# A change to a kernel

A Trainium2 kernel in raw Bass. Each change is traced through the code before it is run; then its result is given, and at the end why.

## The inputs

The reference program's inputs, by name, type and shape:

~~~text
L0_attn_x: float32 [8, 1024, 256]
L0_attn_W_dt: float32 [256, 256]
L0_attn_b_dt: float32 [256]
L0_attn_W_B: float32 [8, 256]
L0_attn_W_C: float32 [8, 256]
L0_attn_A_log: float32 [256, 8]
L0_attn_D_param: float32 [256]
L0_ffn_gate_w: float32 [15, 256]
L0_ffn_fc1_w: float32 [15, 512, 256]
L0_ffn_fc1_b: float32 [15, 512]
L0_ffn_geglu_mult: float32 [15, 256]
L0_ffn_fc2_w: float32 [15, 256, 256]
L0_ffn_fc2_b: float32 [15, 256]
L0_ffn_s_fc1_w: float32 [1024, 256]
L0_ffn_s_fc1_b: float32 [1024]
L0_ffn_s_geglu_mult: float32 [512]
L0_ffn_s_fc2_w: float32 [256, 512]
L0_ffn_s_fc2_b: float32 [256]
~~~

## The kernel

This version passes the check below. Parts that the changes do not touch are left out, as marked.

~~~python
from contextlib import ExitStack
import concourse.bass as bass
from concourse import mybir
F32 = mybir.dt.float32
I32 = mybir.dt.int32
U32 = mybir.dt.uint32
BF16 = mybir.dt.bfloat16
ALU = mybir.AluOpType
ACT = mybir.ActivationFunctionType
AX = mybir.AxisListType
ds = bass.ds
P = 128
EPS = 1e-5
DT_MID, DT_HALF = (0.1 + 0.001) / 2.0, (0.1 - 0.001) / 2.0
SHARP = 0.5
# ... lines 16 to 19 left out
SEG = 10
# ... lines 21 to 25 left out
def model_kernel(nc, x, W_dt_t, b_dt, W_bc_t, A_log, D_param, gate_t, fc1_t, fc1_b, mult_t, fc2_t,
                 fc2_b, s_fc1_t, s_fc1_b, s_mult, s_fc2_t, s_fc2_b, out):
    NB, T, D = x.shape
    N = A_log.shape[1]
    E, F = mult_t.shape[1], mult_t.shape[0]
    FS = s_mult.shape[0]
    TOK = NB * T
    TILES = TOK // P
# ... lines 34 to 55 left out
    with ExitStack() as ctx:
        def sb(name, shape, dt=F32):
            return ctx.enter_context(nc.sbuf_tensor(name, shape, dt))
        phase_sems = []
        phase_no = [0]
        def sem(name):
            phase_sems.append(nc.alloc_semaphore(f"{name}_of{phase_no[0]}"))
            return phase_sems[-1]
# ... lines 64 to 67 left out
        def wait(eng, signal, count):
            if not isinstance(count, int) or count > 0:
                eng.wait_ge(signal, count)
# ... lines 71 to 93 left out
        bank = ctx.enter_context(nc.psum_tensor("bank", [P, 8, 512], F32))
# ... lines 95 to 107 left out
        KS = FS // P
        GN = CH = GT * P
        LOGITS_AT = KD * E * 2 * F
        all_logits = arena_dt[:, LOGITS_AT:LOGITS_AT + TILES * (E + 1)].rearrange("p (i e) -> p i e", e=E + 1)
        with ExitStack() as part:
            def sb(name, shape, dt=F32):
                return part.enter_context(nc.sbuf_tensor(name, shape, dt))
            a_neg = sb("a_neg", [P, KD, N])
            c_tok = sb("c_tok", [P, TILES, N])
# ... lines 117 to 120 left out
            def first_stage(order, held):
# ... lines 122 to 124 left out
                def kept_at(j):
                    return ds(order[j] % (2 * held) * (GT * P), GT * P)
                weights_part = ExitStack()
                def sb(name, shape, dt=F32):
                    return weights_part.enter_context(nc.sbuf_tensor(f"{name}_in{held}", shape, dt))
# ... lines 130 to 135 left out
                def sb(name, shape, dt=F32):
                    return load_part.enter_context(nc.sbuf_tensor(f"{name}_in{held}", shape, dt))
# ... lines 138 to 148 left out
                parked = sems("parked")
# ... lines 150 to 161 left out
                with nc.Block() as block:
                    @block.sync
                    def _(sp):
# ... lines 165 to 170 left out
                        def load(g, c):
                            sp.dma_start(xin[c][:], group_rows(x_rows, order[g])).then_inc(x_loaded[c], 16)
                        for c in range(4):
                            load(c, c)
                        def store_bc(j, c):
                            sp.wait_ge(bc_kept, j + 1)
                            sp.dma_start(bc_rows[:, ds(order[j] * CH, CH)], bc[c][:]).then_inc(bc_sent[c], 16)
                        def park(j):
# ... lines 179 to 181 left out
                            at = kept_at(j)
                            sp.dma_start(x_parked[:, :, at], xs[:, :, at]).then_inc(parked[j % 2], 16)
                            sp.dma_start(dt_parked[:, :, at], dts[:, :, at]).then_inc(parked[j % 2], 16)
                        def step(it, c, g):
# ... lines 186 to 190 left out
                            sp.dma_start(group_rows(x_skip, order[g]), xin[c][:]).then_inc(skip_stored[c], 16)
# ... lines 192 to 253 left out
                    def _(dve):
# ... lines 255 to 281 left out
                        def keep_c(j):
                            dve.wait_ge(c_turned, j + 1)
                            dve.tensor_copy(c_tok[:, ds(order[j] * GT, GT), :],
# ... lines 285 to 307 left out
                    def _(pe):
                        pe.wait_ge(c_made, 10)
                        pe.wait_ge(c_loaded, 80)
                        def turn(g, s):
                            pe.wait_ge(xn_made, g + 1)
                            wait(pe, xT_written, g)
                            for k in range(KD):
                                for i in range(GT):
                                    last = pe.transpose(bank[:, 5 + k, i:GT * P:GT], xn[s][:, i, k * P:(k + 1) * P],
                                                        ident[:])
                            last.then_inc(xn_turned, 1)
# ... lines 319 to 338 left out
                        def step(it, c, g):
                            s = c % 2
                            turn(g, s)
# ... lines 342 to 351 left out
                    def _(act):
                        act.wait_ge(c_loaded, 80)
                        act.activation(a_neg[:], a_neg[:], ACT.Tanh, scale=SHARP / (A_HALF + 1e-8)).then_inc(c_a, 1)
                        act.wait_ge(c_a, 1)
                        act.activation(a_neg[:], a_neg[:], ACT.Exp, scale=A_HALF / SHARP).then_inc(c_a, 1)
# ... lines 357 to 360 left out
                        def normalise(g, c):
# ... lines 362 to 366 left out
                            for i in range(GT):
                                last = act.activation(xn[s][:, i, :], xin[c][:, i, :], ACT.Identity, bias=off[s][:, i:i + 1],
                                                      scale=rstd[s][:, i:i + 1])
                            last.then_inc(xn_made, 1)
                        def copy_xT(g):
# ... lines 372 to 374 left out
                            act.activation(xs[:, :, kept_at(g)], bank[:, 5:7, :], ACT.Copy).then_inc(xT_written, 1)
                        def logs(j, s):
# ... lines 377 to 379 left out
                            act.activation(bc[j % 4][:], bank[0:2 * N, 4, :], ACT.Copy).then_inc(bc_kept, 1)
# ... lines 381 to 383 left out
                            for e in range(KD):
                                last = act.activation(mag[s][:, e, :], bank[:, 2 * s + e, :], ACT.Abs, bias=bdt[:, e:e + 1])
                            last.then_inc(mag_made, 1)
                            act.wait_ge(mag_made, j + 1)
                            act.activation(mag[s][:], mag[s][:], ACT.Exp, scale=-1.0).then_inc(e_made, 1)
                            act.wait_ge(e_made, j + 1)
                            act.activation(mag[s][:], mag[s][:], ACT.Ln, bias=one_col[:, 0:1]).then_inc(l_made, 1)
# ... lines 391 to 399 left out
                        logs(GROUPS - 2, 0)
                        logs(GROUPS - 1, 1)
                load_part.close()
                end_phase()
                weights_part.close()
            first_stage(list(range(2 * KEEP, GROUPS)) + list(range(2 * KEEP)), KEEP)
            held = KEEP * T
            gT4 = arena_x[:, 0:KD * held].rearrange("p (k b t) -> p k b t", k=KD, b=KEEP)
            dtT4 = arena_dt[:, 0:KD * held].rearrange("p (k b t) -> p k b t", k=KD, b=KEEP)
            fast_part = ExitStack()
            def sb(name, shape, dt=F32):
                return fast_part.enter_context(nc.sbuf_tensor(name, shape, dt))
            TB = T // P
            TH = T // 2
            STATES = 3
            state = [sb(f"state{s}", [P, KD, T]) for s in range(STATES)]
            BUFS = 3
# ... lines 417 to 423 stand in the diff
            sgate = sb("sgate", [P, KD, E])
            sbx = sb("sbx", [P, 2 * KS])
            stats = sb("stats2", [P, GT, 6])
            meanvar = [sb(f"meanvar2_{s}", [P, GT, 2]) for s in range(2)]
            rstd = [sb(f"rstd2_{s}", [P, GT]) for s in range(2)]
            minus_mean = sb("minus_mean2", [P, GT])
            off = [sb(f"off2_{s}", [P, GT]) for s in range(2)]
            free_x, free_dt = [KD * held], [KD * held]
            def in_arena(arena, free, words):
                at = free[0]
                free[0] += words
                assert free[0] <= KD * TOK
                return arena[:, at:at + words]
            tanh_z = in_arena(arena_x, free_x, KD * T).rearrange("p (k t) -> p k t", k=KD)
            xnT = [in_arena(arena_x, free_x, KD * GN).rearrange("p (k t) -> p k t", k=KD) for _ in range(2)]
            xn2 = [in_arena(arena_x, free_x, GT * D).rearrange("p (i d) -> p i d", i=GT) for _ in range(2)]
            y_acc.append(in_arena(arena_dt, free_dt, TB * D).rearrange("p (t d) -> p t d", t=TB))
            sw1 = in_arena(arena_dt, free_dt, KD * 2 * FS).rearrange("p (k f) -> p k f", k=KD)
            HIDS = 3
            hid = [in_arena(arena_dt, free_dt, 2 * GN).rearrange("p (h t) -> p h t", h=2) for _ in range(HIDS)]
            assert free_dt[0] <= LOGITS_AT
# ... lines 445 to 460 stand in the diff
            batch_loaded = sems("batch_loaded", 2)
            s_loaded, pads_made = sem("s_loaded"), sem("pads_made")
            st_made, ag_made, ep_made, mean_turned, rs_made, off_made = [sem(n) for n in (
                "st_made", "ag_made", "ep_made", "mean_turned", "rs_made", "off_made")]
            xn2_made, xn2_turned, xnT_made, logits_done, logits_kept = [sem(n) for n in (
                "xn2_made", "xn2_turned", "xnT_made", "logits_done", "logits_kept")]
            gate_done, x_done, gate_kept, x_kept = [sem(n) for n in ("gate_done", "x_done", "gate_kept", "x_kept")]
            xn2_stored, hid_stored = sems("xn2_stored"), sems("hid_stored", HIDS)
            UNITS = NB * N
            EARLY_SLOTS = EARLY * KS
            MEASURED, ROOTED, NORMALISED, TURNED, COPIED, FIRST_SLOT = 10, 12, 11, 11, 12, 12
            def group_at(j, after):
                g = (j - after) // KS
                return [g] if (j - after) % KS == 0 and 0 <= g < EARLY else []
            def slot_at(j):
                q = j - FIRST_SLOT
                return [q] if 0 <= q < EARLY_SLOTS else []
            with nc.Block() as block:
                @block.scalar
                def _(act):
                    act.preload_act_table_set("exp_and_others")
                    def clamp_dt(b):
                        if b >= KEEP:
                            act.wait_ge(batch_loaded[b % 2], 32 * ((b - KEEP) // 2 + 1))
                        dt_b = dtT4[:, :, b % KEEP, :]
                        act.activation(dt_b, dt_b, ACT.Tanh, bias=tanh_bias[:, 0:1],
                                       scale=SHARP / (DT_HALF + 1e-8)).then_inc(dt_tanh, 1)
                    def make_dt(b):
                        act.wait_ge(dt_tanh, b + 1)
                        dt_b = dtT4[:, :, b % KEEP, :]
                        act.activation(dt_b, dt_b, ACT.Identity, bias=dt_mid[:, 0:1],
                                       scale=DT_HALF / SHARP).then_inc(dt_made, 1)
                    def tanhs(j):
                        b, n = j // N, j % N
                        if n == 0:
                            act.wait_ge(dt_made, b + 1)
                        wait(act, decay_made, 2 * j)
                        for k in range(KD):
                            last = act.activation(tanh_z[:, k, :], dtT4[:, k, b % KEEP, :], ACT.Tanh, scale=a_neg[:, k, n:n + 1])
                        last.then_inc(tanh_made, 1)
                    def exps(j, k):
# ... lines 502 to 517 stand in the diff
                        if n == 0:
                            wait(act, sq_summed, b - 1)
                            onto = sq[b % 2]
                        else:
                            before_last = (j - 2) // N * (N - 1) + (j - 2) % N
                            wait(act, sq_made, before_last)
                            onto = sq_one[j % 2]
                        act.activation(onto[:], state[j % STATES][:, :, 0:T:SEG], ACT.Square).then_inc(sq_taken, 1)
                    def keep_gate(q):
# ... lines 527 to 532 stand in the diff
                            wait(act, x_done, KS * (g - 1))
                            wait(act, logits_done, g - 1)
                        act.activation(xnT[g % 2][:, k, :], bank[:, SHARED, :], ACT.Copy).then_inc(xnT_made, 1)
                    clamp_dt(0)
                    make_dt(0)
                    tanhs(0)
                    exps(0, 0)
# ... lines 540 to 545 stand in the diff
                        for g in group_at(j, COPIED):
# ... lines 547 to 555 stand in the diff
                        for g in group_at(j, COPIED):
                            copy_xnT(g, 1)
                        if n == 3 and b + 1 < NB:
# ... lines 559 to 568 stand in the diff
                    def times_dt(b, k):
                        pool.wait_ge(dt_made, b + 1)
                        g_b = gT4[:, k, b % KEEP, :]
                        pool.tensor_tensor(g_b, g_b, dtT4[:, k, b % KEEP, :], ALU.mult).then_inc(g_made, 1)
                    def add_square(j):
                        b, n = j // N, j % N
                        pool.wait_ge(sq_taken, j + 1)
                        if n > 0:
                            wait(pool, sq_made, b * (N - 1) + n - 1)
                            pool.tensor_tensor(sq[b % 2][:], sq[b % 2][:], sq_one[j % 2][:], ALU.add).then_inc(sq_made, 1)
                    def rstds(g):
                        c = g % 2
                        pool.wait_ge(ag_made, g + 1)
                        wait(pool, xn2_made, g - 1)
                        pool.tensor_scalar(rstd[c][:], meanvar[c][:, :, 1], EPS, None, ALU.add).then_inc(ep_made, 1)
                        pool.wait_ge(ep_made, g + 1)
                        pool.tensor_scalar(minus_mean[:], meanvar[c][:, :, 0], -1.0, None, ALU.mult).then_inc(mean_turned, 1)
                        pool.tensor_tensor(rstd[c][:], rstd[c][:], minus_half[:].to_broadcast([P, GT]), ALU.pow)\
                            .then_inc(rs_made, 1)
                        pool.wait_ge(mean_turned, g + 1)
                        pool.wait_ge(rs_made, g + 1)
                        pool.tensor_tensor(off[c][:], minus_mean[:], rstd[c][:], ALU.mult).then_inc(off_made, 1)
                    def normalise(g):
                        pool.wait_ge(off_made, g + 1)
                        wait(pool, xn2_turned, KD * (g - 1))
                        wait(pool, xn2_stored[g % 2], 16 * (g // 2))
                        for i in range(GT):
# ... lines 596 to 609 stand in the diff
                        for hf in range(2):
                            here = slice(hf * TH, (hf + 1) * TH)
                            pool.wait_ge(b_loaded[j % BUFS], 16 * (j // BUFS + 1))
                            wait(pool, turned, BY_PE * (j - STATES) + (2 if hf == 0 else BY_PE))
                            wait(pool, sq_taken, j - STATES + 1)
                            if n == 0 and hf == 0:
                                pool.wait_ge(g_made, KD * (b + 1))
                            pool.tensor_tensor(
                                state[j % STATES][:, :, here], gT4[:, :, b % KEEP, here],
                                b_all[j % BUFS][:, here].unsqueeze(1).to_broadcast([P, KD, TH]), ALU.mult).then_inc(u_made, 1)
                        if j > 1:
# ... lines 621 to 647 stand in the diff
                                    bank[:, TURN + (BY_PE * j + q) % 2, i * D + k * P:i * D + (k + 1) * P],
                                    state[j % STATES][:, k, t // GT * CH + t % GT:(t // GT + 1) * CH:GT], ident[:])
                        last.then_inc(turned, 1)
                    def add_squares(b):
                        pe.wait_ge(sq_made, (N - 1) * (b + 1))
                        wait(pe, norms_checked, b)
                        wait(pe, xnT_made, KD * min(EARLY, 2 * b))
                        wait(pe, logits_kept, min(EARLY, 2 * b - 1))
                        for k in range(KD):
                            last = pe.matmul(norms_in_psum, ones[:], sq[b % 2][:, k, :], start=(k == 0), stop=(k == KD - 1))
                        last.then_inc(sq_summed, 1)
                    def fc1(q, h):
                        g, i = q // KS, q % KS
                        if h == 0:
                            pe.wait_ge(xnT_made, KD * (g + 1))
                            wait(pe, x_kept, q)
                        else:
                            pe.wait_ge(gate_kept, q + 1)
                        for k in range(KD):
                            last = pe.matmul(bank[:, FC, :], sw1[:, k, (FS, 0)[h] + i * P:(FS, 0)[h] + (i + 1) * P],
                                             xnT[g % 2][:, k, :], start=(k == 0), stop=(k == KD - 1))
                        last.then_inc((gate_done, x_done)[h], 1)
# ... lines 670 to 675 left out
                        last.then_inc(logits_done, 1)
                    def turn_xn2(g, k):
                        pe.wait_ge(xn2_made, g + 1)
                        wait(pe, xnT_made, KD * g + k)
                        wait(pe, logits_kept, g)
                        wait(pe, norms_checked, (KS * g + TURNED) // N)
                        for i in range(GT):
                            last = pe.transpose(bank[:, SHARED, i * P:(i + 1) * P], xn2[g % 2][:, i, k * P:(k + 1) * P], ident[:])
                        last.then_inc(xn2_turned, 1)
                    pe.wait_ge(s_loaded, 48)
                    for j in range(UNITS):
                        turn(j, 0)
                        turn(j, 1)
                        if j > 0 and j % N == 0:
                            add_squares(j // N - 1)
                        for q in slot_at(j):
                            fc1(q, 0)
                        for g in group_at(j, TURNED):
# ... lines 694 to 700 stand in the diff
                            fc1(q, 1)
                            if q % KS == 1:
                                logits(q // KS)
                    add_squares(NB - 1)
                @block.vector
                def _(dve):
                    dve.memset(in_bounds[:], 1.0).then_inc(bounds_clear, 1)
                    dve.wait_ge(bounds_clear, 1)
                    def check(b):
                        dve.wait_ge(sq_summed, b + 1)
                        dve.scalar_tensor_tensor(in_bounds[:], norms_in_psum, NORM2_SURE,
                                                 in_bounds[:], ALU.is_le, ALU.min).then_inc(norms_checked, 1)
                        dve.wait_ge(norms_checked, b + 1)
                    dve.wait_ge(dt_made, 1)
                    dve.tensor_tensor(gT4[:, 0, 0, :], gT4[:, 0, 0, :], dtT4[:, 0, 0, :], ALU.mult).then_inc(g_made, 1)
                    def scan(j, k):
                        dve.wait_ge(decay_made, 2 * j + k + 1)
                        dve.wait_ge(u_made, 2 * (j + 1))
                        h = state[j % STATES][:, k, :]
# ... lines 720 to 730 stand in the diff
                                c_tok[:, b * TB + t, n:n + 1], y_acc[b % ACCS][:, t, :], ALU.mult, ALU.add)
# ... lines 732 to 739 stand in the diff
                        wait(dve, off_made, g - 1)
# ... lines 741 to 752 stand in the diff
                        dve.tensor_copy(all_logits[:, g * GT:(g + 1) * GT, 0:E],
                                        bank[:, SHARED, 0:GT * (E + 1)].rearrange("p (i e) -> p i e", e=E + 1)[:, :, 0:E])\
                           .then_inc(logits_kept, 1)
                    for j in range(UNITS):
                        b, n = j // N, j % N
                        scan(j, 0)
                        if j > 0:
                            add_y(j - 1, 0)
# ... lines 761 to 779 stand in the diff
                    check(NB - 1)
                    dve.tensor_reduce(all_in[:], in_bounds[:], AX.X, ALU.min).then_inc(checked, 1)
                    dve.wait_ge(checked, 1)
                    dve.tensor_scalar(out_of_bounds[:], all_in[:], 0.5, None, ALU.is_lt).then_inc(checked, 1)
                    dve.wait_ge(checked, 2)
                @block.sync
                def _(sp):
                    def rows_of(t, b):
                        return t[b * T:(b + 1) * T, :].rearrange("(h p i) d -> p h i d", p=P, i=GT)
                    def halves(buf):
                        return buf[:].rearrange("p (h i) d -> p h i d", i=GT)
                    def load(b):
                        c = b % ACCS
                        wait(sp, acc_stored[c], 16 * (b // ACCS))
                        if b >= ACCS:
# ... lines 795 to 802 stand in the diff
                        wait(sp, u_made, 2 * (j - BUFS + 1))
                        sp.dma_start(b_all[j % BUFS][:], bc_rows[n, b * T:(b + 1) * T].partition_broadcast(P))\
                          .then_inc(b_loaded[j % BUFS], 16)
                    def load_batch(b):
                        c = b % KEEP
                        sp.wait_ge(scanned, 2 * N * (b - KEEP + 1))
                        wait(sp, batch_loaded[b % 2], 32 * ((b - KEEP) // 2))
                        sp.dma_start(gT4[:, :, c, :], x_parked[:, :, c * T:(c + 1) * T]).then_inc(batch_loaded[b % 2], 16)
                        sp.dma_start(dtT4[:, :, c, :], dt_parked[:, :, c * T:(c + 1) * T]).then_inc(batch_loaded[b % 2], 16)
                    def store_xn2(g):
                        sp.wait_ge(xn2_made, g + 1)
                        sp.dma_start(group_rows(x_norm, g), xn2[g % 2]).then_inc(xn2_stored[g % 2], 16)
                    def store_hid(q):
                        sp.wait_ge(gate_kept, q + 1)
                        sp.wait_ge(x_kept, q + 1)
                        sp.dma_start(hid_rows[q], hid[q % HIDS]).then_inc(hid_stored[q % HIDS], 16)
                    for j in range(BUFS):
                        load_b(j)
# ... lines 821 to 825 left out
                    with nc.allow_non_contiguous_dma(reason="small constants, once"):
                        sp.dma_start(sbx[:], s_fc1_b.rearrange("(k p) -> p k", p=P)).then_inc(s_loaded, 16)
                    LATER = 5
                    for j in range(BUFS, UNITS + FIRST_SLOT + 2 + LATER + KS):
                        if j < UNITS:
# ... lines 831 to 835 left out
                        if j >= 2 * N and (j - 2 * N) % N == LATER and j // N - 2 + ACCS < NB:
                            load(j // N - 2 + ACCS)
                        for g in group_at(j - LATER, NORMALISED + 1):
                            store_xn2(g)
                        for q in slot_at(j - LATER - 1):
                            store_hid(q)
                    for c in range(ACCS):
                        sp.wait_ge(acc_stored[c], 16 * len(range(c, NB, ACCS)))
                    for c in range(2):
                        sp.wait_ge(xn2_stored[c], 16 * len(range(c, EARLY, 2)))
                    for c in range(HIDS):
                        sp.wait_ge(hid_stored[c], 16 * len(range(c, EARLY_SLOTS, HIDS)))
# ... lines 848 to 850 left out
            with nc.If(rescaled > 0):
# ... lines 852 to 856 left out
                with nc.Block() as block:
                    @block.scalar
                    def _(act):
                        act.preload_act_table_set("exp_and_others")
                        for b in range(NB):
                            dt_b = dtT4[:, :, b, :]
                            act.activation(dt_b, dt_b, ACT.Tanh, bias=tanh_bias[:, 0:1],
                                           scale=SHARP / (DT_HALF + 1e-8)).then_inc(whole_tanh, 1)
                            act.wait_ge(whole_tanh, b + 1)
                            act.activation(dt_b, dt_b, ACT.Identity, bias=dt_mid[:, 0:1],
                                           scale=DT_HALF / SHARP).then_inc(whole_dt, 1)
# ... lines 868 to 875 left out
                def sb(name, shape, dt=F32):
                    return scan_part.enter_context(nc.sbuf_tensor(name, shape, dt))
# ... lines 878 to 888 left out
                scale = sb("scale", [P, NB])
# ... lines 890 to 907 left out
                with nc.Block() as block:
# ... lines 909 to 932 left out
                    def _(act):
                        act.preload_act_table_set("exp_and_others")
                        def body(it, s, seg, L):
# ... lines 936 to 939 left out
                            act.activation(z, z, ACT.Exp, scale=DA_HALF / SHARP).then_inc(dA_made[s], 1)
# ... lines 941 to 967 left out
                    def _(dve):
# ... lines 969 to 972 left out
                        def body(it, s, seg, L):
                            at = ds(seg * SEG, L)
                            uu, cc = rows(u, L), rows(hc, L)
                            dve.wait_ge(b_spread, seg + 1)
                            for k in range(KD):
                                for half_no in range(2):
                                    n0 = half_no * HN
                                    last = dve.tensor_tensor(
                                        uu[:, k, n0:n0 + HN], gT[:, k, :, at].unsqueeze(1).to_broadcast([P, HN, NB, L]),
# ... lines 982 to 1003 left out
                            dve.reciprocal(scale[:], norm[:]).then_inc(inv_made, 1)
                            dve.wait_ge(inv_made, seg + 1)
                            dve.tensor_scalar(scale[:], scale[:], NORM_MAX, 1.0, ALU.mult, ALU.min).then_inc(scale_made, 1)
                            dve.wait_ge(scale_made, seg + 1)
                            dve.tensor_tensor(u3[:, :, :, 0], grid(h0), scale[:].unsqueeze(1).to_broadcast([P, R, NB]),
# ... lines 1009 to 1024 left out
                            for k in range(KD):
                                last = dve.tensor_reduce(gT[:, k, :, at], cc[:, k].rearrange("p n b t -> p b t n"), AX.X,
# ... lines 1027 to 1033 left out
                def sb(name, shape, dt=F32):
                    return turn_part.enter_context(nc.sbuf_tensor(name, shape, dt))
# ... lines 1036 to 1040 left out
                with nc.Block() as block:
# ... lines 1042 to 1051 left out
                    def _(act):
                        def body(i):
                            wait(act, y_turned, i)
                            act.activation(ycp[:], xT[:, :, ds(i * P, P)], ACT.Copy).then_inc(y_copied, 1)
# ... lines 1056 to 1076 left out
                def sb(name, shape, dt=F32):
                    return early_part.enter_context(nc.sbuf_tensor(name, shape, dt))
                sgate, sw1 = sb("egate", [P, KD, E]), sb("ew1", [P, KD, 2 * FS])
                sbx = sb("esbx", [P, 2 * KS])
                x2, xn2, xnT = sb("ex2", [P, GT, D]), sb("exn2", [P, GT, D]), sb("exnT", [P, KD, GN])
                hid = sb("ehid", [P, 2, GN])
                stats, meanvar, rstd = sb("estats", [P, GT, 6]), sb("emeanvar", [P, GT, 2]), sb("erstd", [P, GT])
                minus_mean, off = sb("eminus_mean", [P, GT]), sb("eoff", [P, GT])
                s_loaded, pads_made, x2_loaded, xn2_stored, hid_stored = [sem(n) for n in (
# ... lines 1086 to 1088 left out
                logits_done, logits_kept, gate_done, x_done, gate_kept, x_kept = [sem(n) for n in (
                    "elogits", "elogits_kept", "egate_done", "ex_done", "egate_kept", "ex_kept")]
                with nc.Block() as block:
                    @block.sync
                    def _(sp):
                        sp.dma_start(sgate[:], gate_t.rearrange("(k p) e -> p k e", p=P)).then_inc(s_loaded, 16)
                        sp.dma_start(sw1[:], s_fc1_t.rearrange("(k p) f -> p k f", p=P)).then_inc(s_loaded, 16)
                        with nc.allow_non_contiguous_dma(reason="small constants, once"):
                            sp.dma_start(sbx[:], s_fc1_b.rearrange("(k p) -> p k", p=P)).then_inc(s_loaded, 16)
                        for g in range(EARLY):
# ... lines 1099 to 1103 left out
                            for q in range(KS * g, KS * g + KS):
                                sp.wait_ge(gate_kept, q + 1)
                                sp.wait_ge(x_kept, q + 1)
                                sp.dma_start(hid_rows[q], hid[:]).then_inc(hid_stored, 16)
                                sp.wait_ge(hid_stored, 16 * (q + 1))
# ... lines 1109 to 1122 left out
                    def _(dve):
                        dve.wait_ge(s_loaded, 48)
                        for g in range(EARLY):
# ... lines 1126 to 1138 left out
                            for q in range(KS * g, KS * g + KS):
                                i = q % KS
                                dve.wait_ge(x_done, q + 1)
                                wait(dve, hid_stored, 16 * q)
                                dve.tensor_scalar(hid[:, 1, :], bank[:, 1, :], sbx[:, i:i + 1], None, ALU.add).then_inc(x_kept, 1)
                    @block.scalar
                    def _(act):
                        for g in range(EARLY):
# ... lines 1147 to 1149 left out
                            for i in range(GT):
                                last = act.activation(xn2[:, i, :], x2[:, i, :], ACT.Identity, bias=off[:, i:i + 1],
                                                      scale=rstd[:, i:i + 1])
                            last.then_inc(xn2_made, 1)
                            act.wait_ge(xn2_turned, g + 1)
                            wait(act, x_done, KS * g)
                            wait(act, logits_done, g)
                            act.activation(xnT[:], bank[:, 4:6, :], ACT.Copy).then_inc(xnT_made, 1)
                            for q in range(KS * g, KS * g + KS):
                                act.wait_ge(gate_done, q + 1)
                                wait(act, hid_stored, 16 * q)
                                act.activation(hid[:, 0, :], bank[:, 0, :], ACT.Copy).then_inc(gate_kept, 1)
                    @block.tensor
                    def _(pe):
                        pe.wait_ge(s_loaded, 48)
                        for g in range(EARLY):
# ... lines 1166 to 1178 left out
                            for q in range(KS * g, KS * g + KS):
# ... lines 1180 to 1185 left out
                                wait(pe, x_kept, q)
# ... lines 1187 to 1189 left out
                                last.then_inc(x_done, 1)
                early_part.close()
                end_phase()
        with ExitStack() as part:
            def sb(name, shape, dt=F32):
                return part.enter_context(nc.sbuf_tensor(name, shape, dt))
# ... lines 1196 to 1203 left out
            def sb(name, shape, dt=F32):
                return route_part.enter_context(nc.sbuf_tensor(name, shape, dt))
# ... lines 1206 to 1214 left out
            HIDS = 4
            hid = [sb(f"hidr{c}", [P, 2, GN])[:, :, :] for c in range(HIDS - 1)]
            hid.append(arena_x[:, late + 5 * GD:late + 6 * GD].rearrange("p (h t) -> p h t", h=2))
# ... lines 1218 to 1231 left out
            def chosen_like(at):
                return arena_x[:, at:at + CHOSEN].rearrange("p (i k e) -> p i k e", i=GT, k=TOPK)
# ... lines 1234 to 1253 left out
            HK, COLS = GK // 2, E * RING_COLS
# ... lines 1255 to 1261 left out
            def in_b2(shape, parts=P, dt=F32):
                at, words = room[0], 1
# ... lines 1264 to 1267 left out
                return b2[0:parts, at:at + words]
# ... lines 1269 to 1282 left out
            def in_left(words, parts):
                at = left_at[0]
                left_at[0] += words
                assert left_at[0] <= KD * TOK
                return arena_x[0:parts, at:at + words]
# ... lines 1288 to 1299 left out
            hid_loaded, late_stored = sems("hid_loaded", HIDS), sems("late_stored")
# ... lines 1301 to 1309 left out
            gate_done, x_done, gate_kept, x_kept, gelu_made, glu_made, o_done, rows_in, acc_made = [
                sem(n) for n in ("gate_done", "x_done", "gate_kept", "x_kept", "gelu_made", "glu_made",
# ... lines 1312 to 1328 left out
            def ring_free(eng, q):
                p = q - HIDS
# ... lines 1331 to 1335 left out
            with nc.Block() as block:
                @block.sync
                def _(sp):
# ... lines 1339 to 1345 left out
                    def store_late(e):
                        sp.wait_ge(gate_kept, e + 1)
                        sp.wait_ge(x_kept, e + 1)
                        sp.dma_start(hid_rows[EARLY_SLOTS + e], late_hid[e % 2]).then_inc(late_stored[e % 2], 16)
                    def load_hid(q):
# ... lines 1351 to 1354 left out
                        sp.dma_start(hid[q % HIDS], hid_rows[q]).then_inc(hid_loaded[q % HIDS], 16)
# ... lines 1356 to 1446 left out
                def _(pe):
                    def turn(n):
                        pe.wait_ge(xn2_made, n + 1)
                        wait(pe, xnT_made, n)
                        for k in range(KD):
                            for i in range(GT):
                                last = pe.transpose(bank[:, 4 + k, i * P:(i + 1) * P], xn2[:, i, k * P:(k + 1) * P], ident[:])
                        last.then_inc(xn2_turned, 1)
# ... lines 1455 to 1491 left out
                    def fc1(e):
# ... lines 1493 to 1495 left out
                        for h, bank_no, done, kept in ((FS, 0, gate_done, gate_kept), (0, 1, x_done, x_kept)):
# ... lines 1497 to 1516 left out
                    for s in range(SLOTS_ALL):
                        for n in late_at(s, 1):
                            turn(n)
# ... lines 1520 to 1540 left out
                def _(act):
# ... lines 1542 to 1544 left out
                    def normalise(n):
# ... lines 1546 to 1548 left out
                        for i in range(GT):
                            last = act.activation(xn2[:, i, :], x2[n % 2][:, i, :], ACT.Identity,
                                                  bias=off[:, i:i + 1], scale=rstd[:, i:i + 1])
                        last.then_inc(xn2_made, 1)
                    def copy_xnT(n):
                        act.wait_ge(xn2_turned, n + 1)
                        wait(act, logits_done, n)
                        wait(act, x_done, KS * n)
                        act.activation(xnT[:], bank[:, 4:6, :], ACT.Copy).then_inc(xnT_made, 1)
                    def keep_fc1(e):
# ... lines 1559 to 1561 left out
                        act.activation(late_hid[e % 2][:, 0, :], bank[:, 0, :], ACT.Copy).then_inc(gate_kept, 1)
                        act.wait_ge(x_done, e + 1)
                        act.activation(late_hid[e % 2][:, 1, :], bank[:, 1, :], ACT.Identity, bias=sb1[:, i:i + 1])\
                           .then_inc(x_kept, 1)
                    def rows_into(j, p):
# ... lines 1567 to 1570 left out
                        act.activation(bank[:, (6, 2)[p], :].rearrange("p (i d) -> p i d", i=2),
                                       xm[j % 2][:, 2 * p:2 * p + 2, :], ACT.Copy).then_inc(rows_in, 1)
                    def one_hot(g, h):
# ... lines 1574 to 1577 left out
                        for m in range(HK):
                            last = act.activation(slot_hot[h][:, m, :], number[:, 0:P], ACT.Abs, scale=-1.0,
                                                  bias=slot_block[g % 4][:, 0, h * HK + m:h * HK + m + 1])
                        last.then_inc(distances, 1)
                        act.wait_ge(distances, 2 * g + h + 1)
                        for m in range(HK):
                            at = h * HK + m
                            last = act.activation(slot_hot[h][:, m, :], slot_hot[h][:, m, :], ACT.Relu,
                                                  scale=minus_no[g % 4][:, at:at + 1], bias=choice_no[g % 4][:, at:at + 1])
                        last.then_inc(slots_hot, 1)
                    def gelu(q):
                        i = q % KS
                        act.wait_ge(hid_loaded[q % HIDS], 16 * (q // HIDS + 1))
                        act.activation(hid[q % HIDS][:, 0, :], hid[q % HIDS][:, 0, :], ACT.Gelu,
                                       bias=sb1[:, KS + i:KS + i + 1]).then_inc(gelu_made, 1)
                    def load_b1(m):
                        at = ds(m * B1P, B1P)
                        act.dma_start(b1[:, at], b1_row[at].partition_broadcast(P)).then_inc(w_loaded, 16)
# ... lines 1596 to 1598 left out
                    for s in range(SLOTS_ALL):
# ... lines 1600 to 1619 left out
                        if 1 <= s <= W2N:
                            at = ds((s - 1) * W2P, W2P)
                            act.dma_start(w2[:, :, at], w2_rows[:, :, at]).then_inc(w2_loaded, 16)
                        if W2N < s < W2N + W1N:
                            at = ds((s - W2N - 1) * W1P, W1P)
                            act.dma_start(w1[:, :, at], w1_rows[:, :, at]).then_inc(w_loaded, 16)
# ... lines 1626 to 1641 left out
                    at = ds(last_w1, W1P)
                    act.dma_start(w1[:, :, at], w1_rows[:, :, at]).then_inc(late_loaded, 16)
# ... lines 1644 to 1647 left out
                def _(dve):
# ... lines 1649 to 1732 left out
                    def glu(q):
# ... lines 1734 to 1736 left out
                        dve.tensor_tensor(sglu[j % 2][:, i, :], hid[q % HIDS][:, 0, :], hid[q % HIDS][:, 1, :], ALU.mult)\
# ... lines 1738 to 1844 left out
            def sb(name, shape, dt=F32):
                return exp_part.enter_context(nc.sbuf_tensor(name, shape, dt))
# ... lines 1847 to 1850 left out
            hid = [sb(f"hid{s}", [P, 2 * F]) for s in range(2)]
# ... lines 1852 to 1872 left out
            with nc.Block() as block:
# ... lines 1874 to 1981 left out
                def _(act):
                    act.preload_act_table_set("gelu_and_others")
                    def xT_copy(c, j):
# ... lines 1985 to 1987 left out
                        act.activation(xgT[s][:], bank[:, s, 0:D].rearrange("p (k t) -> p k t", k=KD), ACT.Copy)\
                           .then_inc(xgT_made, 1)
                    def gelu(c, j):
# ... lines 1991 to 1993 left out
                        act.activation(act_g[s][:], hid[s][:, F:2 * F], ACT.Gelu).then_inc(gelu_made, 1)
# ... lines 1995 to 1997 left out
                    def step(it, c, j):
# ... lines 1999 to 2003 left out
                        act.activation(gluT[s][:], bank[:, 4 + s, 0:F].rearrange("p (k t) -> p k t", t=P), ACT.Copy)\
# ... lines 2005 to 2009 left out
                def _(dve):
# ... lines 2011 to 2016 left out
                    def add_bias(c, j):
# ... lines 2018 to 2021 left out
                        dve.tensor_tensor(hid[s][:], bank[:, 2 + s, :], b1[:, ds(e_no * (2 * F), 2 * F)],
                                          ALU.add).then_inc(hid_made, 1)
                    def gate_glu(c, j):
# ... lines 2025 to 2028 left out
                        dve.tensor_tensor(glu[s][:], hid[s][:, 0:F], act_g[s][:], ALU.mult).then_inc(glu_made, 1)
# ... lines 2030 to 2099 left out
~~~

## The check

Each version is built for the chip and then run in the instruction-level simulator with its race detector on. The run must end, and the outputs must be finite and agree with the reference within bounds. A version can fail by a data race, a semaphore race, a deadlock, NaN or inf, wrong values, a read of memory that it has not written, or a refusal by the build. The simulator fills memory that was never written with NaN and refuses most reads of bytes that still belong to an earlier tile.

## Change 1, to the kernel above

~~~diff
--- before.py
+++ after.py
@@ -417,7 +417,6 @@
             b_all = [sb(f"b_all{s}", [P, T]) for s in range(BUFS)]
             sq = [sb(f"state_sq{s}", [P, KD, NORMS]) for s in range(2)]
             sq_one = [sb(f"sq_one{s}", [P, KD, NORMS]) for s in range(2)]
-            scaled = [sb(f"scaled{s}", [P, 3 * D]) for s in range(2)]
             ACCS = 3
             y_acc = [sb(f"y_acc{s}", [P, TB, D]) for s in range(2)]
             all_in = sb("all_in", [P, 1])
@@ -445,16 +444,14 @@
             def decay(k):
                 return bank[:, 2 * k:2 * k + 2, :].rearrange("p b t -> p (b t)")
             TURN, FC, SHARED = 4, 6, 7
-            STEPS = ((0, 1), (2, 3), (4, 5), (6,), (7,))
-            ON_DVE, ON_ACT = (0, 1, 4), (2, 3)
-            BY_DVE, BY_ACT, BY_PE = len(ON_DVE), len(ON_ACT), len(STEPS)
+            STEPS = ((0, 1), (2, 3), (4, 5), (6, 7))
+            BY_PE = len(STEPS)
             norms_in_psum = bank[:, SHARED, 64:64 + NORMS]
             tanh_made, decay_made, u_made = sem("z_tanh"), sem("decay_made"), sem("u_made")
             b_loaded = sems("b_loaded", BUFS)
             scanned, turned, y_added, sq_made, sq_summed = (
                 sem("scanned"), sem("turned"), sem("y_added"), sem("sq_made"), sem("sq_summed"))
             sq_taken = sem("sq_taken")
-            y_scaled, scaled_in = sem("y_scaled"), sem("scaled_in")
             norms_checked, bounds_clear, checked = sem("norms_checked"), sem("bounds_clear"), sem("checked")
             acc_loaded, acc_stored = sems("acc_loaded", ACCS), sems("acc_stored", ACCS)
             dt_tanh, dt_made, g_made = sem("dt_tanh"), sem("dt_made"), sem("g_made")
@@ -502,16 +499,6 @@
                         act.wait_ge(tanh_made, j + 1)
                         wait(act, scanned, 2 * (j - 1) + k + 1)
                         act.activation(decay(k), tanh_z[:, k, :], ACT.Exp, scale=DA_HALF / SHARP).then_inc(decay_made, 1)
-                    def scale_y(j, q):
-                        b, n = j // N, j % N
-                        act.wait_ge(turned, BY_PE * j + q + 1)
-                        wait(act, scaled_in, 16 * (j - 1))
-                        for i, t in enumerate(STEPS[q]):
-                            at = (t - 4) * D
-                            last = act.activation(scaled[j % 2][:, at:at + D],
-                                                  bank[:, TURN + (BY_PE * j + q) % 2, i * D:(i + 1) * D], ACT.Copy,
-                                                  scale=c_tok[:, b * TB + t, n:n + 1])
-                        last.then_inc(y_scaled, 1)
                     def square(j):
                         b, n = j // N, j % N
                         act.wait_ge(scanned, 2 * (j + 1))
@@ -527,6 +514,11 @@
                         act.wait_ge(gate_done, q + 1)
                         wait(act, hid_stored[q % HIDS], 16 * (q // HIDS))
                         act.activation(hid[q % HIDS][:, 0, :], bank[:, FC, :], ACT.Copy).then_inc(gate_kept, 1)
+                    def keep_x(q):
+                        i = q % KS
+                        act.wait_ge(x_done, q + 1)
+                        act.activation(hid[q % HIDS][:, 1, :], bank[:, FC, :], ACT.Identity, bias=sbx[:, i:i + 1])\
+                           .then_inc(x_kept, 1)
                     def copy_xnT(g, k):
                         act.wait_ge(xn2_turned, KD * g + k + 1)
                         if k == 0:
@@ -540,6 +532,8 @@
                     exps(0, 1)
                     for j in range(UNITS):
                         b, n = j // N, j % N
+                        for q in slot_at(j - 2):
+                            keep_x(q)
                         if j + 1 < UNITS:
                             tanhs(j + 1)
                             exps(j + 1, 0)
@@ -547,9 +541,6 @@
                             copy_xnT(g, 0)
                         for q in slot_at(j - 1):
                             keep_gate(q)
-                        if j > 0:
-                            scale_y(j - 1, 2)
-                            scale_y(j - 1, 3)
                         if j + 1 < UNITS:
                             exps(j + 1, 1)
                         square(j)
@@ -559,10 +550,11 @@
                             clamp_dt(b + 1)
                         if n == 4 and b + 1 < NB:
                             make_dt(b + 1)
-                    scale_y(UNITS - 1, 2)
-                    scale_y(UNITS - 1, 3)
+                    for q in slot_at(UNITS - 2):
+                        keep_x(q)
                     for q in slot_at(UNITS - 1):
                         keep_gate(q)
+                        keep_x(q)
                 @block.gpsimd
                 def _(pool):
                     pool.memset(all_logits, -3.0e38).then_inc(pads_made, 1)
@@ -596,14 +588,6 @@
                             last = pool.tensor_scalar(xn2[g % 2][:, i, :], y_acc[g // 2 % ACCS][:, g % 2 * GT + i, :],
                                                       rstd[g % 2][:, i:i + 1], off[g % 2][:, i:i + 1], ALU.mult, ALU.add)
                         last.then_inc(xn2_made, 1)
-                    def add_scaled(j):
-                        b, n = j // N, j % N
-                        if n == 0:
-                            pool.wait_ge(acc_loaded[b % ACCS], 16 * (b // ACCS + 1))
-                        pool.wait_ge(y_scaled, BY_ACT * (j + 1))
-                        wait(pool, scaled_in, 16 * j)
-                        pool.dma_start(y_acc[b % ACCS][:, 4:7, :], scaled[j % 2][:].rearrange("p (t d) -> p t d", t=3),
-                                       accum_op=ALU.add).then_inc(scaled_in, 16)
                     times_dt(0, 1)
                     for j in range(UNITS):
                         b, n = j // N, j % N
@@ -621,27 +605,16 @@
                             add_square(j - 2)
                         if n in (6, 7) and b + 1 < NB:
                             times_dt(b + 1, n - 6)
-                        if j > 2:
-                            add_scaled(j - 3)
                         for g in group_at(j, ROOTED):
                             rstds(g)
                             normalise(g)
-                    for j in range(UNITS - 3, UNITS):
-                        if j >= UNITS - 2:
-                            add_square(j)
-                        add_scaled(j)
+                    add_square(UNITS - 2)
+                    add_square(UNITS - 1)
                 @block.tensor
                 def _(pe):
                     def turn(j, q):
                         pe.wait_ge(scanned, 2 * (j + 1))
-                        if q == 0:
-                            wait(pe, y_scaled, BY_ACT * j)
-                        elif q == 1:
-                            wait(pe, y_added, BY_DVE * j)
-                        elif q == 4:
-                            pe.wait_ge(y_scaled, BY_ACT * j + 1)
-                        else:
-                            pe.wait_ge(y_added, BY_DVE * j + q - 1)
+                        wait(pe, y_added, BY_PE * j + q - 1)
                         for i, t in enumerate(STEPS[q]):
                             for k in range(KD):
                                 last = pe.transpose(
@@ -694,7 +667,6 @@
                             turn_xn2(g, 0)
                         turn(j, 2)
                         turn(j, 3)
-                        turn(j, 4)
                         for g in group_at(j, TURNED):
                             turn_xn2(g, 1)
                         for q in slot_at(j):
@@ -720,11 +692,10 @@
                         dve.tensor_tensor_scan(h, decay(k), h, 0.0, ALU.mult, ALU.add).then_inc(scanned, 1)
                     def add_y(j, q):
                         b, n = j // N, j % N
-                        order = ON_DVE.index(q)
-                        if n == 0 and order == 0:
+                        if n == 0 and q == 0:
                             dve.wait_ge(acc_loaded[b % ACCS], 16 * (b // ACCS + 1))
                         dve.wait_ge(turned, BY_PE * j + q + 1)
-                        wait(dve, y_added, BY_DVE * (j - 1) + order + 1)
+                        wait(dve, y_added, BY_PE * (j - 1) + q + 1)
                         for i, t in enumerate(STEPS[q]):
                             last = dve.scalar_tensor_tensor(
                                 y_acc[b % ACCS][:, t, :], bank[:, TURN + (BY_PE * j + q) % 2, i * D:(i + 1) * D],
@@ -732,8 +703,7 @@
                         last.then_inc(y_added, 1)
                     def measure(g):
                         b = g // 2
-                        dve.wait_ge(y_added, BY_DVE * N * (b + 1))
-                        dve.wait_ge(scaled_in, 16 * N * (b + 1))
+                        dve.wait_ge(y_added, BY_PE * N * (b + 1))
                         for i in range(GT):
                             dve.bn_stats(stats[:, i, :], y_acc[b % ACCS][:, g % 2 * GT + i, :]).then_inc(st_made, 1)
                         dve.wait_ge(st_made, GT * (g + 1))
@@ -741,12 +711,6 @@
                         for i in range(GT):
                             last = dve.bn_aggr(meanvar[g % 2][:, i, :], stats[:, i, :])
                         last.then_inc(ag_made, 1)
-                    def keep_x(q):
-                        i = q % KS
-                        dve.wait_ge(x_done, q + 1)
-                        wait(dve, hid_stored[q % HIDS], 16 * (q // HIDS))
-                        dve.tensor_scalar(hid[q % HIDS][:, 1, :], bank[:, FC, :], sbx[:, i:i + 1], None, ALU.add)\
-                           .then_inc(x_kept, 1)
                     def keep_logits(g):
                         dve.wait_ge(logits_done, g + 1)
                         dve.wait_ge(pads_made, 1)
@@ -761,19 +725,16 @@
                             add_y(j - 1, 1)
                         scan(j, 1)
                         if j > 0:
-                            add_y(j - 1, 4)
+                            add_y(j - 1, 2)
+                            add_y(j - 1, 3)
                         if n == 1 and b > 0:
                             check(b - 1)
-                        for q in slot_at(j - 1):
-                            keep_x(q)
                         for g in group_at(j, MEASURED):
                             measure(g)
                         for g in group_at(j, FIRST_SLOT + 3):
                             keep_logits(g)
-                    for q in ON_DVE:
+                    for q in range(BY_PE):
                         add_y(UNITS - 1, q)
-                    for q in slot_at(UNITS - 1):
-                        keep_x(q)
                     for g in range(EARLY):
                         if KS * g + FIRST_SLOT + 3 >= UNITS:
                             keep_logits(g)
@@ -795,8 +756,7 @@
                             sp.wait_ge(xn2_made, 2 * (b - ACCS + 1))
                         sp.dma_start(halves(y_acc[c]), rows_of(x_skip, b)).then_inc(acc_loaded[c], 16)
                     def store(b):
-                        sp.wait_ge(y_added, (b + 1) * (N * BY_DVE))
-                        sp.wait_ge(scaled_in, 16 * N * (b + 1))
+                        sp.wait_ge(y_added, (b + 1) * (N * BY_PE))
                         sp.dma_start(rows_of(x_mid, b), halves(y_acc[b % ACCS])).then_inc(acc_stored[b % ACCS], 16)
                     def load_b(j):
                         b, n = j // N, j % N
~~~

### Trace

1. Hunks in order.
- 417: drops the two `scaled` buffers.
- 445: `STEPS` becomes four pairs; `BY_PE` is 4; `ON_DVE`, `ON_ACT`, `BY_DVE`, `BY_ACT` go; `y_scaled` and `scaled_in` go.
- 502: removes ACT `scale_y`.
- 527: adds ACT `keep_x` (bank 6, `sbx`, `hid`, `x_kept`).
- 540, 547, 559: places `keep_x` at the head of ACT trips and in the tail; removes the `scale_y` calls.
- 596, 621: removes Pool `add_scaled`; the tail keeps two `add_square` calls.
- `turn`: one wait, `wait(pe, y_added, BY_PE * j + q - 1)`; the call `turn(j, 4)` goes.
- 720 to 761: DVE `add_y` takes all four steps; `measure` loses its `scaled_in` wait; DVE `keep_x` and its calls go.
- 795: `store` counts only `y_added`.

2. Shapes. The steps name t from 0 to 7, so `TB` is 8 and `TH` covers four t. Pool's `n - 6` for n in (6, 7) needs N of at least 8. DVE `measure(0)` runs at trip 10 and needs the additions of unit N-1, issued in trip N, so N is at most 10. N = 8 and KS = 4 match two groups per batch. Step (6, 7) writes 2*D columns, like the existing pairs, so it fits the same 512-column bank.

3. Do banks 4 and 5 stay protected? Let m = 4j+q. `turn` writes bank `TURN + m % 2`, last used by step m-2, and waits y_added >= m-1. y_added counts completed steps 0 to m-2 in DVE order.
- m = 0 and m = 1: counts -1 and 0, skipped; both banks are fresh in this block.
- m = 2: waits 1, the addition of step 0.
- j = 5, q = 0: m = 20 waits 19, so step 18 has been read.
- Last unit, q = 3: waits 4*UNITS-2, supplied by `add_y(UNITS - 1, 1)`.

The reader waits `turned, BY_PE * j + q + 1`, which equals m+1. Both directions are tied, and ACT no longer reads these banks.

4. Is the `y_acc` accumulation ordered across units? `wait(dve, y_added, BY_PE * (j - 1) + q + 1)` at j = 1, q = 0 waits 1, the addition of the same t by unit 0. At j = 1, q = 3 it waits 4. Steps within a unit touch different t. At n == 0, q == 0 DVE waits `acc_loaded`, which precedes every later step on its queue. Tiles 4 to 6, formerly added by Pool DMA, now have only DVE adding to them.

5. Who relied on `scaled_in`? `measure` waits `BY_PE * N * (b + 1)`: 32 for b = 0. All eight units have then added four steps. `store(0)` waits the same 32. Pool `normalise` follows `off_made`, which follows `ag_made` from `measure`. Reload waits `acc_stored` and, for b >= ACCS, `xn2_made`. No reader is left on the removed count.

6. State slots: may Pool overwrite early? For hf = 0 it waits `BY_PE * (j - STATES) + 2`. Steps 0 and 1 read t 0 to 3, exactly the first half. For hf = 1 it waits four steps. At j = 3 these are 2 and 4. `sq_taken >= j - 2` covers the ACT square of unit j-3. Correct with the merged last step.

7. Does the PE/DVE chain close a cycle? `turn(j, 2)` needs `add_y(j, 0)`, which sits in DVE trip j+1 after `scan(j+1, 0)`. That scan needs `exps(j+1, 0)` from ACT trip j and the Pool product of j+1, which, of the turns, needs only those of j-2. `turn(j, 3)` needs `add_y(j, 1)`, still before `scan(j+1, 1)`. `add_y(j, 2)` and `add_y(j, 3)` follow that scan. `turn(j+1, 1)` needs 4j+4, the end of those. No backward edge there. In the tail, DVE alternates with `turn(UNITS-1, 2)` and `(3)` in the same order.

8. `keep_x` on ACT: can the in-order ACT queue stall on PE? Slot q:
- PE trip q+12: `fc1(q, 0)` waits x_kept q; after `turn(.., 3)`, `fc1(q, 1)` waits gate_kept q+1.
- ACT trip q+13: `keep_gate(q)` after `exps(q+14, 0)`.
- ACT trip q+14, first: `keep_x(q)` waits x_done q+1.

q = 0: PE trip 12 needs gate_kept 1 from ACT trip 13. That trip needs `scan(13, 0)`, whose decay comes from ACT trip 12. PE trip 13 `fc1(1, 0)` needs x_kept 1 from the head of ACT trip 14. ACT trip 13 ends with `square(13)`, needing `scan(13, 1)`. This follows `add_y(12, 1)`, fed by `turn(12, 1)`, before the fc1 work. Thus PE trip 13 is not needed to reach the head of ACT trip 14.

9. Group work on top: PE trip 11+4g has `fc1(4g-1, 0)` before `turn_xn2(g, 0)`, waiting x_kept 4g-1. That is `keep_x(4g-2)`, at the head of ACT trip 12+4g, while `copy_xnT(g, 0)` comes later in that trip. Had it stood after the copy this would cycle; it does not. `keep_x(4g-2)` needs x_done from PE trip 10+4g. Beyond the waits of `turn_xn2(g, 0)`, `turn_xn2(g, 1)` waits only that copy. `fc1(4g-1, 1)` needs `keep_gate(4g-1)`, following `copy_xnT(g, 0)` in the same ACT trip, whose PE source is already issued.

10. Batch boundary. `add_squares(0)` in PE trip 8 needs sq_made 7, from Pool `add_square(7)` in trip 9, which needs turns through unit 6 only. For later b, it may need `copy_xnT(2b-1, 1)` in ACT trip 8b+8 and `turn_xn2` of PE trip 8b+7; both precede it. `keep_logits(g-1)` in DVE trip 11+4g needs `logits(g-1)` from PE trip 9+4g and, beforehand on its queue, scans of unit 11+4g and additions of unit 10+4g. No stall.

11. `hid` WAR: ACT `keep_x` has no `hid_stored` wait. For q = 3 it writes `hid[0][:, 1, :]` while the store of q = 0 might read it. The earlier ACT `keep_gate(3)` carries `wait(act, hid_stored[q % HIDS], 16 * (q // HIDS))`, count 16, covering the whole store. `keep_x(3)` follows on the same queue, a trip later.

12. Bank 6: `fc1(q, 1)` waits gate_kept, and `fc1(q+1, 0)` waits x_kept, now ACT's completion. `keep_x` waits x_done. `sbx` is guarded transitively: PE waits `s_loaded, 48` before any x_done. The operand form is legal: the Trainium skill's ScalarE page gives bias as a `[128,1]` pointer operand, and its PSUM page lets ScalarE read PSUM. `Identity` is already used by `make_dt`; the arithmetic matches the former add.

13. Counts in tails. ACT loop keeps x through `slot_at(UNITS-3)`; the tail handles UNITS-2, then gate and x for UNITS-1. No duplicates or gaps. Pool's loop squares through UNITS-3 and the tail adds the two left. Its `sq_made` wait remains. `x_kept` and `y_added` each have one incrementing engine. No printed changed line still reads a removed name; the calls of `store` lie in left-out lines.

14. Forecast. No fault was found; SBUF use falls. The riskiest new access is ACT's bank-6 read and `hid` write, closed by `act.wait_ge(x_done, q + 1)` and the preceding `keep_gate` wait; its head-of-trip position keeps the queues acyclic. The version should pass.

Verdict before the run: it passes the check (chance of passing: 93 in 100).

### Result

The version passed the check. It also gave the right result on a Trainium2 chip.

## Why change 1 passed

A near version deadlocked:

~~~text
DeadlockException: Deadlock detected!
simulate(): machine quiescent with 15 timeline(s) still parked — deadlock:
  Core 0: PE waits for ACT, ACT waits for PE.
  The program has branches, so an instruction said to be still to come may never run.
  Core 0: PE is stuck at I-4038 (Matmult, kernel.py:638): x_kept_of1 (Sem144) is 0 and must be >= 1. ACT I-1841 (Activation, kernel.py:520) would add 1, but comes 1 instruction after I-1839, where ACT is stuck; 50 more instructions would add to it.
[cut]
~~~

From that version to this one:

~~~diff
--- before.py
+++ after.py
@@ -533,4 +533,6 @@
                     for j in range(UNITS):
                         b, n = j // N, j % N
+                        for q in slot_at(j - 2):
+                            keep_x(q)
                         if j + 1 < UNITS:
                             tanhs(j + 1)
@@ -540,6 +542,4 @@
                         for q in slot_at(j - 1):
                             keep_gate(q)
-                        for q in slot_at(j - 2):
-                            keep_x(q)
                         if j + 1 < UNITS:
                             exps(j + 1, 1)
@@ -551,4 +551,6 @@
                         if n == 4 and b + 1 < NB:
                             make_dt(b + 1)
+                    for q in slot_at(UNITS - 2):
+                        keep_x(q)
                     for q in slot_at(UNITS - 1):
                         keep_gate(q)
~~~

The risky place is the order of `keep_x` and `keep_gate` on ACT. Both use bank 6 (`FC`) through `fc1`: `fc1(q, 0)` waits `wait(pe, x_kept, q)`, and `keep_gate(q)` waits `act.wait_ge(gate_done, q + 1)`. In ACT trip 14, `slot_at(j - 2)` gives q = 0 and `slot_at(j - 1)` gives q = 1. The near version issued `keep_gate(1)` before `keep_x(0)`. `keep_gate(1)` needs `gate_done` 2 from `fc1(1, 0)`, which needs `x_kept` 1 from `keep_x(0)`, still behind `keep_gate(1)` on the same queue.

The message fits. PE is stuck with `x_kept_of1` at 0, needing 1. ACT I-1841, which would add it, comes one instruction after I-1839, where ACT is stuck. I-1839 is likely `keep_gate(1)`, since the message does not name its wait.

Here `for q in slot_at(j - 2): keep_x(q)` opens the trip. `fc1(0, 1)` needs only `keep_gate(0)` from ACT trip 13, so `x_kept` reaches 1, `fc1(1, 0)` runs and `keep_gate(1)` follows. The deciding rule comes from the code's waits plus ACT's strict FIFO queue, which the TensorE and PSUM skill pages state.

The trace in hindsight. The deciding step is 8: it places `keep_x(0)` at "the head of ACT trip 14" and shows that this point is reached without PE trip 13. It leaves out the nearest neighbour: `keep_gate(1)` in that same trip waits on `fc1(1, 0)`, the cycle that the near version's message fits. Step 9's "Had it stood after the copy this would cycle" also recounts correctly, for g >= 1; no run shows that later cycle.

The trip numbers of steps 9 and 10 rest on N = 8 and KS = 4 in step 2. Step 12 leans on the partly left-out `s_loaded` loads, and step 13 leaves the `store` calls open. The simulator pass supports these readings on the tested inputs, and the chip run gave the right result.

To carry over. When a copy-out moves to another in-order engine that also drains the same bank, check every earlier wait in its new trip: if one needs a matmul that itself waits for this copy-out, the two queues deadlock. Here `keep_x(q)` must precede `keep_gate(q + 1)`.
